# A change to a kernel

A Trainium2 kernel in raw Bass. Each change is traced through the code before it is run; then its result is given, and at the end why.

## The inputs

From the reference program:

~~~python
kernel_name = 'mk_xattn_ffn_d4_seqx_r8_6f6f52'
~~~

The reference program's inputs, by name, type and shape:

~~~text
x: float32 [4, 256, 256]
ctx_2048: float32 [4, 256, 256]
mask_BxSx4224_bf0: bool [4, 256, 528]
L0_xattn_Wq: float32 [256, 256]
L0_xattn_Wk: float32 [64, 256]
L0_xattn_Wv: float32 [64, 256]
L0_xattn_Wfc: float32 [256, 256]
L0_xattn_bfc: float32 [256]
L0_ffn_gate_w: float32 [256, 8]
L0_ffn_w1: float32 [8, 256, 128]
L0_ffn_b1: float32 [8, 128]
L0_ffn_w2: float32 [8, 128, 256]
L0_ffn_b2: float32 [8, 256]
L0_ffn_shared_w1: float32 [256, 256]
L0_ffn_shared_b1: float32 [256]
L0_ffn_shared_w2: float32 [256, 256]
L0_ffn_shared_b2: float32 [256]
L1_xattn_wq: float32 [256, 256]
L1_xattn_wk: float32 [256, 256]
L1_xattn_wv: float32 [256, 256]
L1_xattn_wo: float32 [256, 256]
L1_ffn_w1: float32 [1024, 256]
L1_ffn_w2: float32 [256, 1024]
L2_xattn_Wq: float32 [256, 256]
L2_xattn_Wk: float32 [256, 256]
L2_xattn_Wv: float32 [256, 256]
L2_ffn_W_fc: float32 [1024, 256]
L2_ffn_W_proj: float32 [256, 1024]
L3_xattn_Wq: float32 [256, 256]
L3_xattn_bq: float32 [256]
L3_xattn_Wkv: float32 [256, 512]
L3_xattn_bkv: float32 [512]
L3_xattn_Wp: float32 [256, 256]
L3_xattn_bp: float32 [256]
L3_ffn_router_w: float32 [256, 8]
L3_ffn_w1: float32 [8, 256, 1024]
L3_ffn_w2: float32 [8, 512, 256]
L3_ffn_w_gate: float32 [256, 1024]
L3_ffn_w_up: float32 [256, 1024]
L3_ffn_w_down: float32 [1024, 256]
~~~

## The kernel

This version passes the check below. Parts that the changes do not touch are left out, as marked.

~~~python
from contextlib import ExitStack
import numpy as np
import concourse.bass as bass
from concourse import mybir
F32 = mybir.dt.float32
BF16 = mybir.dt.bfloat16
I16 = mybir.dt.int16
U32 = mybir.dt.uint32
I32 = mybir.dt.int32
ACT = mybir.ActivationFunctionType
ALU = mybir.AluOpType
AX = mybir.AxisListType
P = 128
BATCH, SEQ, D = 4, 256, 256
TOK = BATCH * SEQ
NT = TOK // P
NC = D // P
HALF = TOK // 2
PARTS = 3
# ... lines 20 to 23 left out
        self.nc, self.ctx, self.serial, self.used = nc, ctx, 0, []
        self.X = self.sb(ctx, "X", [P, NT, D], F32)
        self.XN = self.sb(ctx, "XN", [P, NT, D], F32)
        self.XT = self.sb(ctx, "XT", [P, NC, TOK], F32)
# ... lines 28 to 34 left out
        self.PS = ctx.enter_context(nc.psum_tensor("PS", [P, 8, 512], F32))
        self.out_stored = nc.alloc_semaphore("out_stored")
        self.xs_cleared = nc.alloc_semaphore("xs_cleared")
    def sb(self, ctx, name, shape, dt):
        self.serial += 1
        return ctx.enter_context(self.nc.sbuf_tensor(f"sb_{name}_{self.serial}", shape, dt))
    def sem(self, name):
        self.serial += 1
        handle = self.nc.alloc_semaphore(f"{name}_{self.serial}")
        self.used.append(handle)
        return handle
# ... lines 46 to 48 left out
            def _(pool):
                for handle in self.used[0::5]:
                    pool.sem_clear(handle)
            @block.sync
            def _(sp):
                for handle in self.used[1::5]:
                    sp.sem_clear(handle)
            @block.scalar
            def _(act):
                for handle in self.used[2::5]:
                    act.sem_clear(handle)
            @block.vector
            def _(dve):
                for handle in self.used[3::5]:
                    dve.sem_clear(handle)
            @block.tensor
            def _(pe):
                for handle in self.used[4::5]:
                    pe.sem_clear(handle)
# ... lines 68 to 70 left out
    def bank(self, b):
        return self.PS[:, b, :]
    def bank_bf16(self, b):
        return self.PS[:, b, :].bitcast(BF16)
class Chain:
    def __init__(self, eng, sem):
        self.eng, self.sem, self.n = eng, sem, 0
    def __call__(self, ins):
        self.n += 1
        ins.then_inc(self.sem, 1)
        self.eng.wait_ge(self.sem, self.n)
# ... lines 82 to 88 left out
            def _(sp):
                sp.dma_start(core.X[:, :, :], dram["x"].rearrange("(t p) d -> p t d", p=P)).then_inc(loaded, 16)
                sp.wait_ge(loaded, 16)
            @block.gpsimd
            def _(pool):
                pool.memset(core.identf[:, :], 0.0).then_inc(zeroed, 1)
                pool.wait_ge(zeroed, 1)
                pool.affine_select(out=core.identf[:, :], in_=core.identf[:, :], compare_op=ALU.not_equal,
                                   fill=1.0, base=0, pattern=[[-1, P]], channel_multiplier=1).then_inc(made, 1)
                pool.iota(iota_i[:, :], pattern=[[1, 8]], base=0, channel_multiplier=0).then_inc(iota_done, 1)
            @block.vector
            def _(dve):
                dve.wait_ge(made, 1)
                dve.tensor_copy(core.identb[:, :], core.identf[:, :])
                dve.wait_ge(iota_done, 1)
                dve.tensor_copy(core.iota8[:, :], iota_i[:, :])
# ... lines 105 to 111 left out
def layer_norm(core, weights, ahead=None, ahead_features=None):
# ... lines 113 to 120 left out
        RS = core.sb(ctx, "ln_rs", [P, NT], F32)
# ... lines 122 to 126 left out
            def _(sp):
                for dst, src in weights:
                    sp.dma_start(dst, src).then_inc(loaded, 16)
                if weights:
                    sp.wait_ge(loaded, 16 * len(weights))
# ... lines 132 to 153 left out
            def _(act):
                act.wait_ge(var, 1)
                act.activation(SD[:, :], VE[:, :], ACT.Sqrt).then_inc(std, 1)
                act.wait_ge(shift, 1)
                for t in range(1, NT, 2):
                    act.activation(core.XN[:, t, :], core.X[:, t, :], ACT.Identity, bias=SH[:, t:t + 1],
                                   scale=RS[:, t:t + 1]).then_inc(normed_a, 1)
                for half in range(2):
                    dst, src = features(half, 0)
                    act.wait_ge(transposed, 2 * half + 1)
                    act.activation(dst, src, ACT.Copy)
# ... lines 165 to 193 left out
            def _(sp):
                sp.dma_start(BB[:, :], bias_dram.partition_broadcast(P)).then_inc(loaded, 16)
# ... lines 196 to 215 left out
            def _(act):
                for half in range(2):
                    act.wait_ge(transposed, 2 * half + 1)
                    act.activation(core.XT[:, 0, half * HALF:(half + 1) * HALF], core.bank(2 * half),
                                   ACT.Copy).then_inc(evacuated, 1)
# ... lines 221 to 235 left out
def split_store(core, jobs):
    nc = core.nc
    units = []
# ... lines 239 to 243 left out
    high, rest, middle, low, transposed, ev_a, ev_v = (core.sem(n) for n in (
        "high", "rest", "middle", "low", "transposed", "ev_a", "ev_v"))
    split_jobs = [n for n, j in enumerate(jobs) if j[2] == PARTS]
    RING = 6
    stored = [core.sem(f"stored{i}") for i in range(RING)]
    with ExitStack() as ctx:
        PT, R = {}, {}
# ... lines 251 to 299 left out
            def _(sp):
                for u, (n, i, c, m, store) in enumerate(units):
                    sp.wait_ge((ev_a, ev_v)[u % 2], u // 2 + 1)
                    sp.dma_start(store(i, c), TB[0:m, u % RING, :]).then_inc(stored[u % RING], 16)
                for r in range(min(RING, len(units))):
                    sp.wait_ge(stored[r], 16 * ((len(units) - 1 - r) // RING + 1))
def attention_l0(core, Wq, Wk, Wv, VE, q8, k8, ones_dram, scale, prefetch):
# ... lines 307 to 310 left out
    units = [("k", 0, KD, th) for th in range(2)] + [("q", c, P, th) for c in range(NC) for th in range(2)]
    NU = len(units)
# ... lines 313 to 339 left out
     scored, exped, mixed, summed, turned, inverted, normed) = (core.sem(n) for n in names)
# ... lines 341 to 343 left out
    with ExitStack() as ctx:
        QP = core.sb(ctx, "q_parts", [P, NC, PARTS, TOK], BF16)
        KP = core.sb(ctx, "k_parts", [KD, PARTS, TOK], BF16)
        R = core.sb(ctx, "rest", [P, NU, HALF], F32)
# ... lines 348 to 351 left out
        NP = core.sb(ctx, "negmax_parts", [P, 2, NT // 2, PARTS, PER], BF16)
# ... lines 353 to 360 left out
        with nc.Block() as block:
# ... lines 362 to 415 left out
            def _(pe):
# ... lines 417 to 458 left out
                for u, (name, oc, m, th) in enumerate(units):
                    Wm, src = (Wk, core.CT) if name == "k" else (Wq, core.XT)
# ... lines 461 to 506 left out
            def _(pool):
# ... lines 508 to 515 left out
                for n in range(HALVES):
# ... lines 517 to 521 left out
                    part_of = [NP[:, h, :, i, :] for i in range(PARTS)]
# ... lines 523 to 566 left out
            def _(dve):
                def find_max(m):
                    g, b, j = m // MAXES, m % MAXES // PER, m % PER
                    dve.wait_ge(max_scored, m + 1)
                    dve.tensor_reduce(NM[:, g, 2 * b:2 * b + 2, j:j + 1],
                                      core.bank(shared_bank(("max", m))).rearrange("p (u k) -> p u k", k=SEQ),
                                      axis=AX.X, op=ALU.max, negate=True).then_inc(maxed, 1)
# ... lines 574 to 584 left out
                for n in range(NU + 1):
                    if n < NU:
                        m = units[n][2]
                        dve.wait_ge(high, n + 1)
                        dve.tensor_tensor(R[0:m, n, :], core.PS[0:m, n, :], part(n, 0), ALU.subtract).then_inc(rest, 1)
                    if n >= 1:
                        u, m = n - 1, units[n - 1][2]
                        dve.wait_ge(middle, u + 1)
                        dve.tensor_tensor(part(u, 2), R[0:m, u, :], part(u, 1), ALU.subtract).then_inc(low, 1)
# ... lines 594 to 597 left out
                for kind, i in shared:
                    if kind == "max":
                        find_max(i)
                    elif kind == "turn":
                        norm(i)
def project_features(pe, core, src, Wm, oc, th, bank):
    for c in range(NC):
# ... lines 605 to 611 stand in the diff
    RK, ROWS = PARTS * PR, 96
    ERING, MIX_LAG, LAG, VW = 4, 2, 4, 16
    STEPS = 2 * BATCH
    units = [(name, oc, th) for oc in range(NC) for name in ("k", "q") for th in range(2)]
    NU = len(units)
# ... lines 617 to 622 stand in the diff
    (q_projected, v_projected, squared, meaned, rooted, inverted, scaled, high, rest, middle,
     low, eps_set, mean_in, padded, cleared, ones, v_out, zeroed, stored_q0, stored_1,
     scored, exped, mixed, summed, turned, divided, normed) = (core.sem(n) for n in names)
    stored_k0 = [core.sem(f"stored_k0_{i}") for i in range(PARTS)]
    q_in, k_in = ([core.sem(f"{n}{i}") for i in range(RING)] for n in ("q_in", "k_in"))
    with ExitStack() as ctx:
        VE = core.sb(ctx, "L2VE", [P, NT, 32, VW], F32)
        QP = core.sb(ctx, "q_parts", [P, NC, PARTS, TOK], BF16)
        KP = core.sb(ctx, "k_parts", [P, NC, PARTS, TOK], BF16)
        BM = core.sb(ctx, "block_mean", [P, P], F32)
        EP = core.sb(ctx, "rms_eps", [P, 1], F32)
        N = core.sb(ctx, "rms_normed", [P, 2, HALF], F32)
        R = core.sb(ctx, "rest", [P, 2, HALF], F32)
# ... lines 636 to 642 left out
        def raw(u):
            name, oc, th = units[u]
            return core.bank(raw_bank[(name, oc)] + th)
        def part(u, i):
# ... lines 647 to 652 stand in the diff
                def store(T, dst, oc, i, last, stored):
                    sp.wait_ge((high, middle, low)[i], last + 1)
                    sp.dma_start(dst[32 * oc:32 * oc + 32, i], T[:, oc, i, :]).then_inc(stored, 16)
                def load_k(g, r):
                    sp.dma_start(K[PR * r:PR * (r + 1), g % RING, :],
                                 k8[R8 * g:R8 * (g + 1), r].rearrange("d j t -> d (j t)").unsqueeze(1).to_broadcast(
                                     [R8, PARTS, PER * TOK])).then_inc(k_in[g % RING], 16)
                def load_q(g, r):
                    sp.dma_start(Q[PR * r:PR * (r + 1), g % RING, :],
                                 q8[R8 * g:R8 * (g + 1)].rearrange("d i j t -> (d i) (j t)")
# ... lines 663 to 669 left out
                sp.dma_start(BM[:, :], block_mean).then_inc(mean_in, 16)
                sp.dma_start(K[RK:ROWS, :, :].rearrange("p r t -> p (r t)"), zeros).then_inc(padded, 16)
                sp.dma_start(Q[RK:ROWS, :, :].rearrange("p r t -> p (r t)"), zeros).then_inc(padded, 16)
                for i in range(PARTS):
                    store(KP, k8, 0, i, 1, stored_k0[i])
                for i in range(PARTS):
                    store(QP, q8, 0, i, 3, stored_q0)
                    sp.wait_ge(stored_k0[i], 16)
                    load_k(0, i)
                sp.wait_ge(stored_q0, 16 * PARTS)
# ... lines 680 to 683 left out
                for i in range(PARTS):
                    store(KP, k8, 1, i, 5, stored_1)
                for i in range(PARTS):
                    store(QP, q8, 1, i, 7, stored_1)
                for g in range(RING, GROUPS):
# ... lines 689 to 694 stand in the diff
                    pe.wait_ge(squared, u + 1)
                    if u >= 2:
                        pe.wait_ge(rooted, u - 1)
                    pe.matmul(core.bank(mean_bank(u)), BM[:, :], SQ[:, u % 2, :], start=True, stop=True
                              ).then_inc(meaned, 1)
                def mix(s):
                    g, b, kt = steps[s]
                    pe.wait_ge(exped, s + 1)
                    if kt == 0 and s // 2 >= 2:
                        pe.wait_ge(summed, s // 2 - 1)
# ... lines 705 to 709 left out
                def turn(g):
                    pe.wait_ge(summed, BATCH * (g + 1))
# ... lines 712 to 761 left out
            def _(pool):
                pool.memset(EP[:, :], eps).then_inc(eps_set, 1)
                pool.memset(VE[:, :, :, :], 0.0).then_inc(cleared, 1)
                pool.wait_ge(cleared, 1)
                pool.memset(VE[:, :, :, 8], 1.0).then_inc(ones, 1)
# ... lines 767 to 773 stand in the diff
                        pool.tensor_tensor(piece(core.X), piece(core.X), piece(core.XN), ALU.add)
            @block.scalar
            def _(act):
                act.wait_ge(eps_set, 1)
                for n in range(NU + 3):
                    if n < NU:
                        name, oc, th = units[n]
                        if name == "q":
                            act.wait_ge(q_projected, 2 * oc + th + 1)
                        if n >= 2:
                            act.wait_ge(meaned, n - 1)
                        act.activation(SQ[:, n % 2, :], raw(n), ACT.Square).then_inc(squared, 1)
                    if 1 <= n <= NU:
                        u = n - 1
                        act.wait_ge(meaned, u + 1)
                        if u >= 2:
                            act.wait_ge(scaled, u - 1)
                        act.activation(SD[:, u % 2, :], core.bank(mean_bank(u)), ACT.Sqrt, bias=EP[:, 0:1]
                                       ).then_inc(rooted, 1)
# ... lines 793 to 808 left out
            def _(dve):
# ... lines 810 to 825 left out
                for n in range(1, NU + 2):
                    if n <= NU:
                        u = n - 1
                        dve.wait_ge(rooted, u + 1)
                        dve.reciprocal(SD[:, u % 2, :], SD[:, u % 2, :]).then_inc(inverted, 1)
                        dve.wait_ge(inverted, u + 1)
                        dve.tensor_tensor(N[:, u % 2, :], raw(u), SD[:, u % 2, :], ALU.mult).then_inc(scaled, 1)
                    if n >= 2:
# ... lines 834 to 837 left out
                        dve.tensor_tensor(R[:, u % 2, :], N[:, u % 2, :], part(u, 0), ALU.subtract).then_inc(rest, 1)
                    if n == NU:
                        dve.wait_ge(ones, 1)
                        values(0, 6)
# ... lines 842 to 850 stand in the diff
                    dve.tensor_copy(OS[:, g % 2, b * SEQ:(b + 1) * SEQ], core.PS[:, 4 + n % 2, 0:SEQ]).then_inc(summed, 1)
                    if g >= 1 and b == 2:
                        norm(g - 1)
                norm(GROUPS - 1)
def moe_gelu(core, ctx, W1, W2, B1, B2, GW):
    nc = core.nc
    E, EX = 8, 10
    logits, taken, vmax, diff, ex, gated, turned, turned_out, up, acted, down, added, biased = (core.sem(n) for n in (
        "logits", "taken", "vmax", "diff", "ex", "gated", "turned", "turned_out", "up", "acted", "down", "added",
        "biased"))
    units = [(e, th) for e in range(EX) for th in range(2)]
    NU = len(units)
# ... lines 863 to 870 left out
    H = core.sb(ctx, "hidden", [P, 2, HALF], F32)
    with nc.Block() as block:
        @block.tensor
        def _(pe):
            def go_down(u):
# ... lines 876 to 911 left out
        def _(act):
            act.wait_ge(diff, 1)
            act.activation(EG[:, :], DF[:, :], ACT.Exp).then_inc(ex, 1)
            for u, (e, th) in enumerate(units):
                act.wait_ge(up, u + 1)
                if u >= 2:
                    act.wait_ge(down, u - 1)
                act.activation(H[:, u % 2, :], core.bank(u % 4), ACT.Gelu, bias=B1[:, e:e + 1]).then_inc(acted, 1)
            act.wait_ge(turned, 1)
            act.activation(GT[0:EX, :], core.PS[0:EX, 0:2, :].rearrange("p b n -> p (b n)"), ACT.Copy
                           ).then_inc(turned_out, 1)
        @block.vector
        def _(dve):
            chain = Chain(dve, core.sem("dve_chain"))
# ... lines 926 to 978 left out
    BEFORE = core.sb(ctx, "before", [P, P], F32)
# ... lines 980 to 1020 left out
    chain = Chain(nc.vector, core.sem("dve_chain"))
# ... lines 1022 to 1064 left out
def moe_silu(core, ctx, W1, WGU, WD, GW, xs, ys, out):
    nc = core.nc
    HID, HC = 512, 4
# ... lines 1068 to 1070 left out
    units = ([("shared", 0, t) for t in range(NT)] + [("block", None, b) for b in range(BLOCKS)]
             + [("shared", 1, t) for t in range(NT)])
    NU = len(units)
# ... lines 1074 to 1077 left out
    H = core.sb(ctx, "hidden", [P, 2, HID], F32)
# ... lines 1079 to 1082 left out
    (scattered, x_turned, x_out, up, silued, hidden, h_turned, h_out, down, y_out, merged) = (
        core.sem(n) for n in ("scattered", "x_turned", "x_out", "up", "silued", "hidden", "h_turned", "h_out",
                              "down", "y_out", "merged"))
# ... lines 1086 to 1108 left out
        def _(sp):
            sp.wait_ge(scattered, 16 * 2 * NT)
            for b in range(BLOCKS):
                if b >= XRING:
                    sp.wait_ge(x_turned, b - XRING + 1)
                sp.dma_start(XB[:, b % XRING, :], xs[b * P:(b + 1) * P, :]).then_inc(x_in[b % XRING], 16)
            for t in range(NT):
                sp.wait_ge(merged, 2 * (t + 1))
                sp.dma_start(out[t * P:(t + 1) * P, :], core.X[:, t, :]).then_inc(core.out_stored, 16)
            sp.wait_ge(core.out_stored, 16 * NT)
# ... lines 1119 to 1239 left out
def attention_l1(core, dram, Wq, Wk, Wv, Wo, xs):
    nc = core.nc
    scale = 1.0 / np.sqrt(D).item()
    with ExitStack() as ctx:
# ... lines 1244 to 1258 left out
            def _(sp):
                sp.dma_start(VC[:, :, :], dram["ctx"].rearrange("(t p) d -> p t d", p=P)).then_inc(vc_in, 16)
                sp.wait_ge(vc_in, 16)
                sp.dma_start(xs, dram["zero_row"].to_broadcast([xs.shape[0], D])).then_inc(core.xs_cleared, 16)
# ... lines 1263 to 1292 left out
            def _(act):
                for n, dst, src in copies():
                    if n % 2 == 0:
                        act.wait_ge(projected, n + 1)
                        act.activation(dst, src, ACT.Copy).then_inc(copied_a, 1)
            @block.vector
            def _(dve):
                for n, dst, src in copies():
                    if n % 2 == 1:
                        dve.wait_ge(projected, n + 1)
                        dve.tensor_copy(dst, src).then_inc(copied_v, 1)
        scored, maxed, biased, exped, inverted, normed, turned, turned_out, mixed, mixed_out, projected, added = (
            core.sem(n) for n in ("scored", "maxed", "biased", "exped", "inverted", "normed", "turned", "turned_out",
                                  "mixed", "mixed_out", "projected", "added"))
        with nc.Block() as block:
# ... lines 1308 to 1373 left out
            def _(dve):
# ... lines 1375 to 1379 left out
                def add(u):
# ... lines 1381 to 1400 left out
def ffn_ternary(core, W1, W2):
    nc = core.nc
    HID = 4 * D
    HC = HID // P
    with ExitStack() as ctx:
# ... lines 1406 to 1417 left out
        H = core.sb(ctx, "h_all", [P, NT, HID], F32)
# ... lines 1419 to 1436 left out
        absd, summed, means, inverted, rooted, squared, ready, turned = (core.sem(n) for n in (
            "absd", "summed", "means", "inverted", "rooted", "squared", "ready", "turned"))
        with nc.Block() as block:
# ... lines 1440 to 1457 left out
            def _(pe):
                pe.wait_ge(absd, 2)
                pe.wait_ge(summed, 1)
                pe.matmul(core.PS[:, 0, 0:2], ONES[:, :], AS[:, :], start=True, stop=True).then_inc(means, 1)
                pe.wait_ge(ready, 1)
                for c in range(NC):
                    for t in range(NT):
                        ins = pe.transpose(core.bank_bf16(1 + c)[:, t * P:(t + 1) * P],
                                           XQ[:, t, c * P:(c + 1) * P], core.identb[:, :])
                    ins.then_inc(turned, 1)
            @block.vector
            def _(dve):
                chain = Chain(dve, core.sem("dve_chain"))
                dve.memset(ONES[:, :], 1.0).then_inc(summed, 1)
                chain(dve.tensor_reduce(st["mx"][:, :], core.XN[:, :, :], axis=AX.X, op=ALU.max,
                                        apply_absolute_value=True))
# ... lines 1474 to 1489 left out
        up, once, twice, weights, squared, squared_v, maxed, rooted, rounded, quant, turned, turned_out, down, added = (
            core.sem(n) for n in ("up", "once", "twice", "weights", "squared", "squared_v", "maxed", "rooted",
                                  "rounded", "quant", "turned",
                                  "turned_out", "down", "added"))
        with nc.Block() as block:
# ... lines 1495 to 1550 left out
            def _(dve):
                chain = Chain(dve, core.sem("dve_chain"))
                ternary(dve, chain, 1, W2, T2).then_inc(weights, 1)
                for t in range(NT):
# ... lines 1555 to 1561 left out
                    dve.tensor_reduce(st["mx2"][:, t:t + 1], H[:, t, :], axis=AX.X, op=ALU.max,
                                      apply_absolute_value=True).then_inc(maxed, 1)
                dve.wait_ge(maxed, NT)
                dve.wait_ge(rooted, 1)
                quant_scales(chain, st["n2"][:, :], st["mx2"][:, :], st["r2"][:, :], st["am2"][:, :],
                             st["ia2"][:, :], st["f2"][:, :], st["deq2"][:, :], HID, WM[:, 1:2])
                for t in range(NT + 2):
                    if t < NT:
                        dve.tensor_scalar(H[:, t, :], H[:, t, :], st["f2"][:, t:t + 1], MAGIC,
                                          ALU.mult, ALU.add).then_inc(rounded, 1)
# ... lines 1572 to 1574 left out
                        dve.tensor_scalar(HQ[:, t % 2, :], H[:, t, :], -MAGIC, None, ALU.add).then_inc(quant, 1)
                    if t >= 2:
                        u = t - 2
                        dve.wait_ge(down, u + 1)
                        dve.scalar_tensor_tensor(out=core.X[:, u, :], in0=core.PS[:, 6 + u % 2, 0:D],
                                                 scalar=st["deq2"][:, u:u + 1], in1=core.X[:, u, :],
                                                 op0=ALU.mult, op1=ALU.add).then_inc(added, 1)
def ffn_relu2(core, W1, W2):
# ... lines 1583 to 1705 stand in the diff
                for n, (th, k) in enumerate(units):
                    pool.wait_ge(quart, n + 1)
                    if k == 0:
                        pool.tensor_copy(SUM[:, th, :], S4[:, n % 2, :]).then_inc(pooled, 1)
                    else:
                        pool.wait_ge(pooled, n)
# ... lines 1712 to 1771 stand in the diff
    QS = 1.0 / 127.0
    with ExitStack() as ctx:
        QF = core.sb(ctx, "l3_qf", [P, NT, D], F32)
        TQ = core.sb(ctx, "l3_q_ratio", [P, NT, D], F32)
# ... lines 1776 to 1785 left out
        projected, copied, k_copied, magic, q_inverse, q_ratio, v_out, v_inverse, vq, turned = (core.sem(n) for n in (
# ... lines 1787 to 1808 left out
            def _(pool):
                pool.memset(MG[:, 0:1], MAGIC)
                pool.memset(MG[:, 1:2], -MAGIC).then_inc(magic, 1)
                pool.wait_ge(q_inverse, 1)
                pool.tensor_tensor(heads(TQ[:, :, :]), heads(QF[:, :, :]),
                                   IQ[:, :].unsqueeze(2).to_broadcast([P, NT * HEADS, HD]), ALU.mult
                                   ).then_inc(q_ratio, 1)
# ... lines 1816 to 1834 left out
                chain = Chain(dve, core.sem("dve_chain"))
# ... lines 1836 to 1861 left out
def attention_l3(core, qs, ks, VI, SQS, prefetch):
# ... lines 1863 to 1867 left out
    RING, SRING, ERING = 4, 3, 4
    PER, BRING, TRING, LAG = 2, 3, 5, 9
    units = [(h, t) for h in range(HEADS) for t in range(NT)]
    NU = len(units)
# ... lines 1872 to 1875 left out
    prefetched, cleared, scored, maxed, biased, exped, cast_p, cast_v, mixed, inverted, normed = (core.sem(n) for n in (
        "prefetched", "cleared", "scored", "maxed", "biased", "exped", "cast_p", "cast_v", "mixed", "inverted", "normed"))
    with ExitStack() as ctx:
# ... lines 1879 to 1887 left out
        S = lambda u: core.PS[:, 2 * (u % SRING):2 * (u % SRING) + 2, :].rearrange("p b n -> p (b n)")
# ... lines 1889 to 1895 left out
        with nc.Block() as block:
# ... lines 1897 to 1924 left out
            def cast(eng, u):
# ... lines 1926 to 1931 left out
            def _(pool):
                pool.memset(K[:, :, :].bitcast(F32), 0.0).then_inc(cleared, 1)
                for n in range(NU + 2):
                    if n < NU:
                        h, t = units[n]
                        pool.wait_ge(maxed, n + 1)
                        pool.tensor_scalar(NB[:, n:n + 1], NM[:, n:n + 1], scale_of(h, t), LN255,
                                           ALU.mult, ALU.add).then_inc(biased, 1)
                    if n >= 2 and by_pool[n - 2]:
                        cast(pool, n - 2).then_inc(cast_p, 1)
# ... lines 1942 to 1969 left out
            def _(act):
                for n in range(NU):
                    h, t = units[n]
                    act.wait_ge(biased, n + 1)
                    if n >= ERING:
                        wait_cast(act, n - ERING)
                    act.activation(E[:, n % ERING, :], S(n), ACT.Exp, bias=NB[:, n:n + 1], scale=scale_of(h, t),
                                   accum_out=ZS[:, n:n + 1]).then_inc(exped, 1)
# ... lines 1978 to 1997 left out
def layers_kernel(nc, dram, scratch, out):
    with ExitStack() as ctx:
        core = Core(nc, ctx)
        slot = [0]
        def place(specs):
            W = core.W[slot[0] % 2]
            slot[0] += 1
            at, views, loads = 0, {}, []
# ... lines 2006 to 2019 left out
        w, loads = place([(n, dram[n]) for n in ("L0WqT", "L0WkT", "L0WvT", "L0WfcT")])
# ... lines 2021 to 2023 left out
        w_next, loads = place([("L0gate", dram["L0gate"])])
        with ExitStack() as c0:
# ... lines 2026 to 2046 left out
            w_next, loads = place([(n, dram[n]) for n in ("L1wqT", "L1wkT", "L1wvT", "L1woT")])
# ... lines 2048 to 2050 left out
        w = w_next
        w_next, loads = place([(n, dram[n]) for n in ("L1w1T", "L1w2T")])
        layer_norm(core, loads)
        attention_l1(core, dram, w["L1wqT"], w["L1wkT"], w["L1wvT"], w["L1woT"], scratch["xs"])
        core.recycle()
        w = w_next
        w_next, loads = place([(n, dram[n]) for n in ("L2WqT", "L2WkT", "L2WvT")])
        layer_norm(core, loads)
# ... lines 2059 to 2073 stand in the diff
        W1 = core.sb(ctx, "L3w1", [P, 8, NC * 2 * 512], F32)
        prefetch = [(W1[:, e, c * 4 * D:(c + 1) * 4 * D], dram["L3w1"][e, c * P:(c + 1) * P, :])
                    for e in range(8) for c in range(NC)]
        prefetch += [(core.W2E[:, e, :].rearrange("p (c n) -> p c n", n=D), dram["L3w2"][e].rearrange(
            "(c p) n -> p c n", p=P)) for e in range(8)]
        with ExitStack() as c4:
# ... lines 2080 to 2106 left out
        def _(dve):
            for c in range(NC):
                dve.tensor_scalar(Wm[:, c, :], Wm[:, c, :], SV[:, c:c + 1], None, ALU.mult)
def kernel(**inputs):
# ... lines 2111 to 2117 left out
    by_group = np.arange(D).reshape(8, 4, 8).transpose(0, 2, 1).ravel()
    feature = np.arange(P)
    block_mean = ((feature[:, None] // 32 == feature // 32) & (feature[:, None] % 4 == feature % 4)) / 8
    arrays = {
        "block_mean": block_mean.astype(np.float32), "zero_rows": np.zeros((24, 12 * TOK), ml_dtypes.bfloat16),
        "ones": np.ones((PARTS, 4 * TOK), ml_dtypes.bfloat16),
        "x": a["x"].reshape(TOK, D), "ctx": a["ctx_2048"].reshape(TOK, D), "ctxT": a["ctx_2048"].reshape(TOK, D).T,
        "L0WqT": a["L0_xattn_Wq"][by_group].T, "L0WkT": a["L0_xattn_Wk"].T, "L0WvT": a["L0_xattn_Wv"].T,
        "L0WfcT": a["L0_xattn_Wfc"].T, "L0bfc": a["L0_xattn_bfc"],
        "L0gate": a["L0_ffn_gate_w"], "L0w1": a["L0_ffn_w1"], "L0b1T": a["L0_ffn_b1"].T, "L0w2": a["L0_ffn_w2"],
        "L0b2": a["L0_ffn_b2"], "L0sw1": a["L0_ffn_shared_w1"], "L0sb1T": a["L0_ffn_shared_b1"].reshape(2, P).T,
        "L0sw2": a["L0_ffn_shared_w2"], "L0sb2": a["L0_ffn_shared_b2"].reshape(1, D),
        "zero_row": np.zeros((1, D), np.float32),
# ... lines 2131 to 2137 stand in the diff
        "L3router": a["L3_ffn_router_w"], "L3w1": a["L3_ffn_w1"], "L3w2": a["L3_ffn_w2"],
        "L3wg": a["L3_ffn_w_gate"], "L3wu": a["L3_ffn_w_up"], "L3wd": a["L3_ffn_w_down"],
    }
    arrays = {k: np.ascontiguousarray(v) for k, v in arrays.items()}
    dram = {k: nc.dram_tensor(k, v.shape, mybir.dt.from_np(v.dtype), kind="ExternalInput").ap()
# ... lines 2143 to 2152 left out
~~~

## The check

Each version is built for the chip and then run in the instruction-level simulator with its race detector on. The run must end, and the outputs must be finite and agree with the reference within bounds. A version can fail by a data race, a semaphore race, a deadlock, NaN or inf, wrong values, a read of memory that it has not written, or a refusal by the build. The simulator fills memory that was never written with NaN and refuses most reads of bytes that still belong to an earlier tile.

## Change 1, to the kernel above

~~~diff
--- before.py
+++ after.py
@@ -605,7 +605,7 @@
         ins = pe.matmul(core.bank(bank), Wm[:, c, oc * P:(oc + 1) * P], src[:, c, th * HALF:(th + 1) * HALF],
                         start=(c == 0), stop=(c == NC - 1))
     return ins
-def attention_l2(core, Wq, Wv, q8, k8, block_mean, zeros, eps, scale):
+def attention_l2(core, Wq, Wv, q8, k8, block_mean, zeros, eps, scale, ffn_weights):
     nc = core.nc
     GROUPS, PER, R8, RING = 8, 4, 8, 3
     PR = PARTS * R8
@@ -617,6 +617,9 @@
     raw_bank = {("k", 0): 4, ("q", 0): 0, ("k", 1): 6, ("q", 1): 4}
     steps = [(g, b, kt) for g in range(GROUPS) for b in range(BATCH) for kt in range(2)]
     NS = len(steps)
+    GROUP, LIMIT, QUARTER, FIRST_PAIR = 64, 0.5 + 2.0 ** -9, 512, (7, 18)
+    cast, reduced, scaled_w, above, below, signed, weighted, w_turned = (core.sem(n) for n in (
+        "cast", "reduced", "scaled_w", "above", "below", "signed", "weighted", "w_turned"))
     names = ("q_projected", "v_projected", "squared", "meaned", "rooted", "inverted", "scaled", "high", "rest", "middle",
              "low", "eps_set", "mean_in", "padded", "cleared", "ones", "v_out", "zeroed", "stored_q0", "stored_1",
              "scored", "exped", "mixed", "summed", "turned", "divided", "normed")
@@ -647,6 +650,12 @@
             name, oc, th = units[u]
             return (KP if name == "k" else QP)[:, oc, i, th * HALF:(th + 1) * HALF]
         mean_bank = lambda u: 2 + u % 2
+        flat = lambda T: T.rearrange("p c i t -> p (c i t)")
+        by_group = lambda T: T.rearrange("p (g e) -> p g e", e=GROUP)
+        WB, ABOVE, BELOW = (flat(QP[:, :, :, :])[:, 4 * QUARTER * i:4 * QUARTER * (i + 1)] for i in range(3))
+        QW, QWT = (flat(KP[:, :, :, :])[:, 4 * QUARTER * i:4 * QUARTER * (i + 1)] for i in range(2))
+        GS = core.sb(ctx, "group_sum", [P, 32], F32)
+        SC = core.sb(ctx, "group_scale", [P, 32], BF16)
         with nc.Block() as block:
             @block.sync
             def _(sp):
@@ -689,6 +698,9 @@
                     if g == 4:
                         sp.wait_ge(stored_1, 16 * 2 * PARTS)
                     load(g)
+                for i in range(2):
+                    sp.wait_ge(weighted, i + 1)
+                    sp.dma_start_transpose(QWT.rearrange("p (b n) -> p b n", n=P), QW).then_inc(w_turned, 16)
             @block.tensor
             def _(pe):
                 def mean(u):
@@ -767,7 +779,41 @@
                 for u in range(NU):
                     pool.wait_ge(middle, u + 1)
                     pool.tensor_tensor(part(u, 2), R[:, u % 2, :], part(u, 1), ALU.subtract).then_inc(low, 1)
+                def cast_weights(i):
+                    if i == 0:
+                        for stored in stored_k0:
+                            pool.wait_ge(stored, 16)
+                        pool.wait_ge(stored_q0, 16 * PARTS)
+                        pool.wait_ge(stored_1, 16 * 2 * PARTS)
+                    else:
+                        pool.wait_ge(below, 4 * i)
+                    pool.tensor_copy(WB, ffn_weights[i].rearrange("p a b -> p (a b)")).then_inc(cast, 1)
+                def sign_weights(i):
+                    pool.wait_ge(below, 4 * (i + 1))
+                    pool.tensor_tensor(ABOVE, ABOVE, BELOW, ALU.subtract).then_inc(signed, 1)
+                    if i:
+                        pool.wait_ge(w_turned, 16 * i)
+                def weight_signs(i):
+                    pool.wait_ge(signed, i + 1)
+                    pool.tensor_tensor(by_group(QW), by_group(ABOVE), SC[:, :].unsqueeze(2).to_broadcast([P, 32, GROUP]),
+                                       ALU.mult).then_inc(weighted, 1)
+                def widen(i):
+                    pool.wait_ge(w_turned, 16 * (i + 1))
+                    pool.tensor_copy(ffn_weights[i].rearrange("p a b -> p (a b)"), QWT)
                 for g in range(GROUPS):
+                    if g == 1:
+                        cast_weights(0)
+                    if g == 2:
+                        sign_weights(0)
+                        weight_signs(0)
+                        cast_weights(1)
+                    if g == 4:
+                        widen(0)
+                    if g == 5:
+                        sign_weights(1)
+                        weight_signs(1)
+                    if g == 7:
+                        widen(1)
                     for half in range(2):
                         piece = lambda T: T[:, 4 * half:4 * half + 4, PER * R8 * g:PER * R8 * (g + 1)]
                         pool.wait_ge(normed, 2 * g + half + 1)
@@ -842,9 +888,38 @@
                 values(1, 4)
                 dve.wait_ge(v_out, 2)
                 dve.memset(core.PS[:, 4:6, 0:SEQ], 0.0).then_inc(zeroed, 1)
+                def quantise_weights(i, m):
+                    part_of = lambda T, k: T[:, k * QUARTER:(k + 1) * QUARTER]
+                    if m < 4:
+                        if m == 0:
+                            dve.wait_ge(cast, i + 1)
+                        dve.tensor_reduce(GS[:, 8 * m:8 * m + 8], by_group(part_of(WB, m)), axis=AX.X, op=ALU.add,
+                                          apply_absolute_value=True).then_inc(reduced, 1)
+                    elif m == 4:
+                        dve.wait_ge(reduced, 4 * (i + 1))
+                        if i:
+                            dve.wait_ge(weighted, i)
+                        dve.tensor_scalar(SC[:, :], GS[:, :], 1.0 / GROUP, 1e-8, ALU.mult, ALU.max).then_inc(scaled_w, 1)
+                    else:
+                        k = (m - 5) % 4
+                        dve.wait_ge(scaled_w, i + 1)
+                        S = SC[:, 8 * k:8 * k + 8].unsqueeze(2).to_broadcast([P, 8, GROUP])
+                        if m < 9:
+                            dve.scalar_tensor_tensor(out=by_group(part_of(ABOVE, k)), in0=S, scalar=LIMIT,
+                                                     in1=by_group(part_of(WB, k)), op0=ALU.mult, op1=ALU.is_lt
+                                                     ).then_inc(above, 1)
+                        else:
+                            dve.wait_ge(above, 4 * (i + 1))
+                            dve.scalar_tensor_tensor(out=by_group(part_of(BELOW, k)), in0=S, scalar=-LIMIT,
+                                                     in1=by_group(part_of(WB, k)), op0=ALU.mult, op1=ALU.is_gt
+                                                     ).then_inc(below, 1)
                 for s in range(1, NS, 2):
                     g, b, kt = steps[s]
                     n = s // 2
+                    for i in range(2):
+                        for m in range(2 * (n - FIRST_PAIR[i]), 2 * (n - FIRST_PAIR[i]) + 2):
+                            if 0 <= m < 13:
+                                quantise_weights(i, m)
                     if b == 0 and g >= 2:
                         dve.wait_ge(turned, 2 * (g - 1))
                     dve.wait_ge(mixed, s + 1)
@@ -1583,123 +1658,68 @@
     nc = core.nc
     HID = 4 * D
     HC = HID // P
-    GROUP = 64
-    LIMIT = 0.5 + 2.0 ** -9
     EPS = float(np.finfo(np.float32).eps)
+    up_weights = W1.rearrange("p k (c n) -> p k c n", c=NC)
+    down_weights = W2.rearrange("p c (k n) -> p c k n", k=HC)
+    names = ("up", "relued", "squared", "quart", "pooled", "meaned", "eps_added", "rooted", "inverted", "down",
+             "one_made")
+    (up, relued, squared, quart, pooled, meaned, eps_added, rooted, inverted, down,
+     one_made) = (core.sem(n) for n in names)
+    units = [(th, k) for th in range(2) for k in range(HC)]
+    NU = len(units)
+    down_bank = lambda t: core.PS[:, 3 + t // 2, (t % 2) * D:(t % 2 + 1) * D] if t < 4 else core.PS[
+        :, (2, 5, 6, 7)[t - 4], 0:D]
     with ExitStack() as ctx:
-        Q1 = core.sb(ctx, "grp_w1", [P, NC, HID], BF16)
-        Q2 = core.sb(ctx, "grp_w2", [P, HC, D], BF16)
-        XP = core.sb(ctx, "xparts", [P, PARTS, NC, TOK], BF16)
-        with ExitStack() as prep:
-            BLK = core.sb(prep, "blk", [P, P], BF16)
-            WB, WA, SC = ([core.sb(prep, f"{n}{i}", [P, 2048], BF16) for i in range(2)]
-                          for n in ("w_bf16", "w_abs", "scale"))
-            ABOVE, BELOW = (core.sb(prep, n, [P, 2048], BF16) for n in ("above", "below"))
-            REST = core.sb(prep, "x_rest", [P, NC, TOK], F32)
-            cast, absd, means, blocked, x1, xrest, x2 = (core.sem(n) for n in (
-                "cast", "absd", "means", "blocked", "x1", "xrest", "x2"))
-            with nc.Block() as block:
-                @block.tensor
-                def _(pe):
-                    pe.wait_ge(blocked, 1)
-                    for i in range(2):
-                        pe.wait_ge(absd, i + 1)
-                        for n in range(4):
-                            ins = pe.matmul(core.bank(4 * i + n), BLK[:, :], WA[i][:, n * 512:(n + 1) * 512],
-                                            start=True, stop=True)
-                        ins.then_inc(means, 1)
-                @block.scalar
-                def _(act):
-                    for i, Wm in enumerate((W1, W2)):
-                        act.activation(WB[i][:, :], Wm.rearrange("p a b -> p (a b)"), ACT.Copy).then_inc(cast, 1)
-                        act.wait_ge(cast, i + 1)
-                        act.activation(WA[i][:, :], WB[i][:, :], ACT.Abs).then_inc(absd, 1)
-                        if i == 0:
-                            act.activation(XP[:, 0], core.XT[:, :, :], ACT.Copy).then_inc(x1, 1)
-                    act.wait_ge(xrest, 1)
-                    act.activation(XP[:, 1], REST[:, :, :], ACT.Copy).then_inc(x2, 1)
-                @block.gpsimd
-                def _(pool):
-                    pool.wait_ge(x1, 1)
-                    pool.tensor_tensor(REST[:, :, :], core.XT[:, :, :], XP[:, 0], ALU.subtract).then_inc(xrest, 1)
-                    pool.wait_ge(x2, 1)
-                    pool.tensor_tensor(XP[:, 2], REST[:, :, :], XP[:, 1], ALU.subtract)
-                @block.vector
-                def _(dve):
-                    chain = Chain(dve, core.sem("dve_chain"))
-                    chain(dve.memset(BLK[:, :], 0.0))
-                    dve.memset(BLK[0:GROUP, 0:GROUP], 1.0 / GROUP)
-                    dve.memset(BLK[GROUP:P, GROUP:P], 1.0 / GROUP).then_inc(blocked, 1)
-                    for i, T in enumerate((Q1, Q2)):
-                        dve.wait_ge(means, i + 1)
-                        chain(dve.tensor_scalar(SC[i][:, :], core.PS[:, 4 * i:4 * i + 4, :].rearrange(
-                            "p b n -> p (b n)"), 1e-8, None, ALU.max))
-                        dve.scalar_tensor_tensor(out=ABOVE[:, :], in0=SC[i][:, :], scalar=LIMIT, in1=WB[i][:, :],
-                                                 op0=ALU.mult, op1=ALU.is_lt)
-                        chain(dve.scalar_tensor_tensor(out=BELOW[:, :], in0=SC[i][:, :], scalar=-LIMIT,
-                                                       in1=WB[i][:, :], op0=ALU.mult, op1=ALU.is_gt))
-                        chain(dve.tensor_tensor(BELOW[:, :], ABOVE[:, :], BELOW[:, :], ALU.subtract))
-                        chain(dve.tensor_tensor(T[:, :, :].rearrange("p a b -> p (a b)"), BELOW[:, :], SC[i][:, :],
-                                                ALU.mult))
-        R3 = 3
-        HP = core.sb(ctx, "hparts", [P, 2, PARTS, HC, HALF], BF16)
         R = core.sb(ctx, "relu", [P, 2, HALF], F32)
-        H = core.sb(ctx, "h2", [P, R3, HALF], F32)
-        DR = core.sb(ctx, "h_rest", [P, R3, HALF], F32)
+        H = core.sb(ctx, "h", [P, 2, HC, HALF], F32)
         S4 = core.sb(ctx, "h_sq", [P, 2, HALF], F32)
         SUM = core.sb(ctx, "h_sq_sum", [P, 2, HALF], F32)
         ONE = core.sb(ctx, "one_col", [P, 1], F32)
         MS = core.sb(ctx, "ms", [P, NT], F32)
         RS = core.sb(ctx, "rs", [P, NT], F32)
-        names = ("up", "relued", "squared", "p1", "rest", "p2", "p3", "quart", "summed", "meaned", "rooted",
-                 "inverted", "pooled", "down", "one_made")
-        up, relued, squared, p1, rest, p2, p3, quart, summed, meaned, rooted, inverted, pooled, down, one_made = (
-            core.sem(n) for n in names)
-        units = [(th, k) for th in range(2) for k in range(HC)]
-        NU = len(units)
-        URING = 3
-        down_bank = lambda t: core.PS[:, 3 + t // 2, (t % 2) * D:(t % 2 + 1) * D] if t < 4 else core.PS[
-            :, (5, 6, 7, 1)[t - 4], 0:D]
         with nc.Block() as block:
             @block.tensor
             def _(pe):
                 def go_up(n):
                     th, k = units[n]
-                    if n >= URING:
-                        pe.wait_ge(relued, n - URING + 1)
-                    m = 0
+                    if n >= 2:
+                        pe.wait_ge(relued, n - 1)
                     for c in range(NC):
-                        for i in range(PARTS):
-                            ins = pe.matmul(core.bank(n % URING), Q1[:, c, k * P:(k + 1) * P],
-                                            XP[:, i, c, th * HALF:(th + 1) * HALF],
-                                            start=(m == 0), stop=(m == NC * PARTS - 1))
-                            m += 1
+                        ins = pe.matmul(core.bank(n % 2), up_weights[:, k, c, :],
+                                        core.XT[:, c, th * HALF:(th + 1) * HALF], start=(c == 0), stop=(c == NC - 1))
                     ins.then_inc(up, 1)
                 def go_down(t, k):
-                    th, j = t // 4, t % 4
-                    for i in range(PARTS):
-                        ins = pe.matmul(down_bank(t), HP[:, th, i, k, j * P:(j + 1) * P],
-                                        Q2[:, k, :], start=(k == 0 and i == 0), stop=(k == HC - 1 and i == PARTS - 1))
-                    return ins
-                for n in range(HC + 4):
+                    return pe.matmul(down_bank(t).rearrange("p (c n) -> p c n", c=NC),
+                                     H[:, t // 4, k, (t % 4) * P:(t % 4 + 1) * P], down_weights[:, :, k, :],
+                                     start=(k == 0), stop=(k == HC - 1))
+                def mean(th):
+                    pe.wait_ge(pooled, HC * (th + 1))
+                    for j in range(4):
+                        ins = pe.matmul(core.PS[:, th, j:j + 1], SUM[:, th, j * P:(j + 1) * P], ONE[:, :],
+                                        start=True, stop=True)
+                    ins.then_inc(meaned, 1)
+                for n in range(HC + 2):
                     go_up(n)
-                pe.wait_ge(p3, HC)
+                pe.wait_ge(squared, HC)
                 for j in range(4):
                     for k in range(HC):
-                        go_down(j, k)
-                    go_up(HC + 4 + j)
-                pe.wait_ge(relued, NU)
+                        ins = go_down(j, k)
+                    ins.then_inc(down, 1)
+                    go_up(HC + 2 + j)
+                for n in range(HC + 6, NU):
+                    go_up(n)
+                pe.wait_ge(relued, NU - 1)
+                pe.wait_ge(one_made, 1)
+                mean(0)
                 for k in range(HC):
-                    pe.wait_ge(p3, HC + k + 1)
+                    pe.wait_ge(squared, HC + k + 1)
                     for t in range(4, 8):
                         ins = go_down(t, k)
-                ins.then_inc(down, 1)
-                pe.wait_ge(one_made, 1)
-                pe.wait_ge(pooled, NU)
-                for t in range(NT):
-                    ins = pe.matmul(core.PS[:, 2, t:t + 1], SUM[:, t // 4, (t % 4) * P:(t % 4 + 1) * P], ONE[:, :],
-                                    start=True, stop=True)
-                ins.then_inc(summed, 1)
+                        if k == HC - 1:
+                            ins.then_inc(down, 1)
+                    if k == HC - 3:
+                        pe.wait_ge(relued, NU)
+                        mean(1)
             @block.gpsimd
             def _(pool):
                 pool.memset(ONE[:, :], 1.0).then_inc(one_made, 1)
@@ -1712,60 +1732,42 @@
                         pool.tensor_tensor(SUM[:, th, :], SUM[:, th, :], S4[:, n % 2, :], ALU.add).then_inc(pooled, 1)
             @block.scalar
             def _(act):
-                for n in range(NU + 2):
+                def root(th):
+                    T = slice(4 * th, 4 * th + 4)
+                    act.wait_ge(eps_added, th + 1)
+                    act.activation(RS[:, T], MS[:, T], ACT.Sqrt).then_inc(rooted, 1)
+                for n in range(NU + 1):
                     if n < NU:
                         act.wait_ge(up, n + 1)
                         if n >= 2:
                             act.wait_ge(squared, n - 1)
-                        act.activation(R[:, n % 2, :], core.bank(n % URING), ACT.Relu).then_inc(relued, 1)
-                    if 1 <= n <= NU:
+                        act.activation(R[:, n % 2, :], core.bank(n % 2), ACT.Relu).then_inc(relued, 1)
+                    if n >= 1:
                         u = n - 1
                         th, k = units[u]
                         act.wait_ge(squared, u + 1)
-                        act.activation(HP[:, th, 0, k, :], H[:, u % R3, :], ACT.Copy).then_inc(p1, 1)
                         if u >= 2:
                             act.wait_ge(pooled, u - 1)
-                        act.activation(S4[:, u % 2, :], H[:, u % R3, :], ACT.Square).then_inc(quart, 1)
-                    if n >= 2:
-                        u = n - 2
-                        th, k = units[u]
-                        act.wait_ge(rest, u + 1)
-                        act.activation(HP[:, th, 1, k, :], DR[:, u % R3, :], ACT.Copy).then_inc(p2, 1)
-                act.wait_ge(meaned, 1)
-                act.activation(RS[:, :], MS[:, :], ACT.Sqrt).then_inc(rooted, 1)
+                        act.activation(S4[:, u % 2, :], H[:, th, k, :], ACT.Square).then_inc(quart, 1)
+                root(0)
+                root(1)
             @block.vector
             def _(dve):
-                for n in range(NU + 2):
-                    if n < NU:
-                        dve.wait_ge(relued, n + 1)
-                        if n >= R3:
-                            dve.wait_ge(quart, n - R3 + 1)
-                            dve.wait_ge(rest, n - R3 + 1)
-                        dve.tensor_tensor(H[:, n % R3, :], R[:, n % 2, :], R[:, n % 2, :], ALU.mult
-                                          ).then_inc(squared, 1)
-                    if 1 <= n <= NU:
-                        u = n - 1
-                        th, k = units[u]
-                        dve.wait_ge(p1, u + 1)
-                        if u >= R3:
-                            dve.wait_ge(p3, u - R3 + 1)
-                        dve.tensor_tensor(DR[:, u % R3, :], H[:, u % R3, :], HP[:, th, 0, k, :], ALU.subtract
-                                          ).then_inc(rest, 1)
-                    if n >= 2:
-                        u = n - 2
-                        th, k = units[u]
-                        dve.wait_ge(p2, u + 1)
-                        dve.tensor_tensor(HP[:, th, 2, k, :], DR[:, u % R3, :], HP[:, th, 1, k, :], ALU.subtract
-                                          ).then_inc(p3, 1)
-                dve.wait_ge(summed, 1)
-                dve.tensor_scalar(MS[:, :], core.PS[:, 2, 0:NT], 1.0 / HID, EPS, ALU.mult, ALU.add).then_inc(meaned, 1)
-                dve.wait_ge(rooted, 1)
-                dve.reciprocal(RS[:, :], RS[:, :]).then_inc(inverted, 1)
-                dve.wait_ge(inverted, 1)
-                dve.wait_ge(down, 1)
-                for t in range(NT):
-                    dve.scalar_tensor_tensor(out=core.X[:, t, :], in0=down_bank(t), scalar=RS[:, t:t + 1],
-                                             in1=core.X[:, t, :], op0=ALU.mult, op1=ALU.add)
+                for n, (th, k) in enumerate(units):
+                    dve.wait_ge(relued, n + 1)
+                    dve.tensor_tensor(H[:, th, k, :], R[:, n % 2, :], R[:, n % 2, :], ALU.mult).then_inc(squared, 1)
+                for th in range(2):
+                    T = slice(4 * th, 4 * th + 4)
+                    dve.wait_ge(meaned, th + 1)
+                    dve.tensor_scalar(MS[:, T], core.PS[:, th, 0:4], 1.0 / HID, EPS, ALU.mult, ALU.add
+                                      ).then_inc(eps_added, 1)
+                    dve.wait_ge(rooted, th + 1)
+                    dve.reciprocal(RS[:, T], RS[:, T]).then_inc(inverted, 1)
+                    dve.wait_ge(inverted, th + 1)
+                    for t in range(4 * th, 4 * th + 4):
+                        dve.wait_ge(down, t + 1)
+                        dve.scalar_tensor_tensor(out=core.X[:, t, :], in0=down_bank(t), scalar=RS[:, t:t + 1],
+                                                 in1=core.X[:, t, :], op0=ALU.mult, op1=ALU.add)
 def quantise_l3(core, Wq, Wv, bq, bk, bv, QI, KF, VI, SQS, SV):
     nc = core.nc
     HEADS, HD = 16, 16
@@ -2059,15 +2061,15 @@
         ffn_ternary(core, w["L1w1T"], w["L1w2T"])
         core.recycle()
         w = w_next
-        w_next, loads = place([(n, dram[n]) for n in ("L2W1T", "L2W2T")])
+        w_next, loads = place([(n, dram[n]) for n in ("L2W1", "L2W2")])
         layer_norm(core, loads, ahead_features=w["L2WkT"])
         attention_l2(core, w["L2WqT"], w["L2WvT"], scratch["q2"], scratch["k2"], dram["block_mean"], dram["zero_rows"],
-                     1e-6, 8 ** -0.5)
+                     1e-6, 8 ** -0.5, (w_next["L2W1"], w_next["L2W2"]))
         core.recycle()
         w = w_next
         w_next, loads = place([(n, dram[n]) for n in ("L3Wq", "L3Wk", "L3Wv", "L3Wp", "L3bq", "L3bk", "L3bvT")])
         layer_norm(core, loads)
-        ffn_relu2(core, w["L2W1T"], w["L2W2T"])
+        ffn_relu2(core, w["L2W1"], w["L2W2"])
         core.recycle()
         w = w_next
         layer_norm(core, [], w["L3Wk"])
@@ -2131,7 +2133,7 @@
         "L1wqT": a["L1_xattn_wq"].T, "L1wkT": a["L1_xattn_wk"].T, "L1wvT": a["L1_xattn_wv"].T,
         "L1woT": a["L1_xattn_wo"].T, "L1w1T": a["L1_ffn_w1"].T, "L1w2T": a["L1_ffn_w2"].T,
         "L2WqT": a["L2_xattn_Wq"][by_group].T, "L2WkT": wkv[0::2][by_group].T, "L2WvT": wkv[1::2].T,
-        "L2W1T": a["L2_ffn_W_fc"].T, "L2W2T": a["L2_ffn_W_proj"].T,
+        "L2W1": a["L2_ffn_W_fc"], "L2W2": a["L2_ffn_W_proj"],
         "L3Wq": a["L3_xattn_Wq"], "L3Wk": l3kv[:, :D], "L3Wv": l3kv[:, D:], "L3Wp": a["L3_xattn_Wp"],
         "L3bq": np.broadcast_to(a["L3_xattn_bq"], (P, D)), "L3bk": np.broadcast_to(l3b[:D], (P, D)),
         "L3bvT": l3b[D:].reshape(NC, P).T, "L3bp": a["L3_xattn_bp"],
~~~

### Trace

1. Hunks in order.
 - `attention_l2` gains `ffn_weights`, and eight semaphores `cast` to `w_turned`.
 - WB, ABOVE and BELOW alias QP. QW and QWT alias KP. GS and SC are new.
 - SP gains two `dma_start_transpose` calls. Pool gains cast, sign, weight and widen steps at g=1,2,4,5,7. DVE gains `quantise_weights` in its pair loop.
 - `ffn_relu2` loses the prep block and the HP, DR, XP, Q1 and Q2 buffers. It keeps H whole, runs fp32 matmuls, and changes its PSUM banks and counts.
 - The callers and arrays use `L2W1` and `L2W2`, untransposed.

2. Do the aliases fit? QP holds 2*3*1024 = 6144 bf16 per partition. WB, ABOVE and BELOW take 2048 each, exactly 6144. QW and QWT take 4096 of KP's 6144. GS adds 128 bytes and SC 64. The ffn buffers shrink: H is 32 KiB and HP was 48 KiB, with XP and the rest gone.

3. Is QP/KP still in use when `cast_weights(0)` writes WB? Pool first waits for each `stored_k0` at 16, `stored_q0` at 48 and `stored_1` at 96. `stored_1` receives three KP and three QP stores, 6*16 = 96, so the count is full. Each store follows high, middle or low for its units. The PE-side loads take `k8` and `q8` from DRAM. The low parts read part 1 on pool itself, and DVE's part 0 reads precede middle. The aliases are free.

4. DVE schedule. n = s//2 runs 0..31 with g = n//4. For i=0: n=7 does m=0,1; n=9 m=4,5; n=11 m=8,9; n=13 m=12. For i=1 the same runs from n=18 to 24.
 `dve.wait_ge(cast, 1)` at n=7 needs pool past g=0, that is `normed` 2. norm(0) is called at g=1, b=2, n=6, before n=7. The SP stores for oc 1 stand before the RING load loop. No cycle there.

5. Pool at g=2 starts after norm(1) (n=10) and waits `below` 4, given at n=13; DVE needs nothing from pool between. Then signed 1, weighted 1, cast 2. DVE at n=18 waits cast 2: pool needs nothing later than n=13 for it. At n=20, m=4 waits `weighted` 1, already due. Pool g=4 follows norm(3) at n=18 and waits w_turned 16. SP reaches the transpose after load(7); its ring waits are in omitted lines, but they concern PE's progress, and DVE through n=24 needs only cast 2 and weighted 1. Pool g=5 follows norm(4) at n=22 and waits `below` 8, given at n=24. g=7 waits w_turned 32. Every wait has its source earlier.

6. Hazards among the quantise buffers.
 - GS: m=4 waits reduced 4(i+1). For i=1 the rewrite of GS follows `wait_ge(scaled_w, 1)` in i=0.
 - SC: read by DVE and by `weight_signs(0)`; the rewrite waits `weighted` 1, which follows below 4.
 - WB: the second cast comes after `below` 4. m>=9 waited `above` 4, so all its readers are finished.
 - ABOVE/BELOW: i=1 writes follow the weighted 1 wait. The in-place subtract is closed by `signed` before pool rereads; the Trainium skill warns that Pool instructions are no barrier between cores, but here each partition stays on its core and a wait exists anyway.

7. Transposes. QW is read after `weighted`. Pool rewrites it only after w_turned 16. QWT is read by `widen(0)` without an increment, then rewritten by the second transpose after weighted 2. Could widen(0) still be reading? Each Q7 takes its shares in turn, and weighted 2 comes from a later pool instruction whose completion needs all eight cores, so widen(0) is done.
 Form: 2-byte, SBUF destination, 128 partitions, on SP, as the DMA page requires. No other transposing stream appears in the printed lines.

8. Layout. `L2W1` is 1024x256, so a [P,8,256] view with flat column k*256+c*128+p. Block b=2k+c transposes to QWT[p,b,n] = W[k*128+n, c*128+p]. `"p k (c n) -> p k c n"` then gives contraction d on partitions and hidden n as columns, matching XT[:, c]. `L2W2` is 256x1024, [P,2,1024]; b=8c+k gives W[c*128+n, k*128+p], and `down_weights[:, :, k, :]` is [P,2,128] for output feature c*128+n. The view's chunking is in `place`, omitted; L1w2T (1024x256) is loaded by the same call. The new axis order rests on the transpose placing 128-column blocks in b.

9. Arithmetic. Groups of 64 lie on the reduced axis, now free. The sum of |bf16| in fp32 times 1/64, max 1e-8, rounded to bf16, equals the old mean path apart from fp32 summation order. in0*LIMIT < in1 gives ABOVE and in0*-LIMIT > in1 gives BELOW, as before. Sign times scale is exact in bf16. GS is F32, so no low-precision accumulation.

10. Do the weights exist when cast? The loads go through `layer_norm(core, loads, ...)`, whose SP waits `loaded`. The slot differs from the L2Wq one, since `place` alternates. widen writes after the cast's reads, through the below wait.

11. `ffn_relu2`, PE. go_up covers 0..9, 10..13, 14..15: 16 units. Bank n%2 is reused after relued n-1, the ACT read of n-2. Entry to go_down waits squared 8; up is already at 10, so relu 0..7 can proceed. n=10 needs relued 9, with up 9 given. No block.
 R: ACT at n waits squared n-1. S4: waits pooled u-1. H is never reused.

12. PSUM. Banks 3 and 4 hold t=0..3, two per bank; t0 ends all k before t1 starts, so a cleared flag hurts no open group. Banks 2,5,6,7 hold t=4..7, one each, interleaved in k safely. mean(0) writes bank 0 after relued 15, where n=14 was the last bank 0 unit; n=15 is in bank 1. mean(1) writes bank 1 after relued 16 at k=5, with pooled 16 depending on nothing PE owes after up 16. DVE reads bank 0 only after meaned 1, when PE writes 2,5,6,7 or 1. DVE reads banks 3 and 4 later still. DVE at t=4 waits down 5: PE has left bank 2.

13. Tail. eps_added 1, rooted 1, inverted 1 for slice 0:4, then 2 for 4:8. ACT's root(1) touches other columns than DVE's. down reaches 8: four in the j loop, four at k=7. `SUM[:, 0]` is final at pooled 8, and ONE is covered by `one_made`. The new fp32 stationary and moving operands are both F32. No name of the removed block stays in use.

14. Weighing. No fault follows from the printed lines. The riskiest access is the second transpose's write of QWT over `widen(0)`'s read, closed by `sp.wait_ge(weighted, i + 1)`. The remaining doubt is the 3-D destination form of the transpose, and the hidden `place` and SP ring lines. The forecast is a pass.

Verdict before the run: it passes the check (chance of passing: 83 in 100).

### Result

The version passed the check. It also gave the right result on a Trainium2 chip.

## Why change 1 passed

A near version deadlocked:

~~~text
DeadlockException: Deadlock detected!
simulate(): machine quiescent with 62 timeline(s) still parked — deadlock:
  core 0 I-4608: parked on SemWait { wait: SyncWait { sync_type: semaphore, id: 136, ant_name: Some("scored_304"), wait_mode: sem_ge_imm, wait_value: Some(40), wait_reg: None }, receive_overhead_ns: 0 }
  core 0 I-5041: parked on SemWait { wait: SyncWait { sync_type: semaphore, id: 139, ant_name: Some("summed_307"), wait_mode: sem_ge_imm, wait_value: Some(14), wait_reg: None }, receive_overhead_ns: 29 }
[cut]
~~~

From that version to this one:

~~~diff
--- before.py
+++ after.py
@@ -618,5 +618,5 @@
     steps = [(g, b, kt) for g in range(GROUPS) for b in range(BATCH) for kt in range(2)]
     NS = len(steps)
-    GROUP, LIMIT, QUARTER, FIRST_PAIR = 64, 0.5 + 2.0 ** -9, 512, 7
+    GROUP, LIMIT, QUARTER, FIRST_PAIR = 64, 0.5 + 2.0 ** -9, 512, (7, 18)
     cast, reduced, scaled_w, above, below, signed, weighted, w_turned = (core.sem(n) for n in (
         "cast", "reduced", "scaled_w", "above", "below", "signed", "weighted", "w_turned"))
@@ -804,18 +804,19 @@
                     if g == 1:
                         cast_weights(0)
-                    if g == 4:
+                    if g == 2:
                         sign_weights(0)
                         weight_signs(0)
                         cast_weights(1)
-                    if g == 6:
+                    if g == 4:
                         widen(0)
+                    if g == 5:
                         sign_weights(1)
                         weight_signs(1)
+                    if g == 7:
+                        widen(1)
                     for half in range(2):
                         piece = lambda T: T[:, 4 * half:4 * half + 4, PER * R8 * g:PER * R8 * (g + 1)]
                         pool.wait_ge(normed, 2 * g + half + 1)
                         pool.tensor_tensor(piece(core.X), piece(core.X), piece(core.XN), ALU.add)
-                    if g == 6:
-                        widen(1)
             @block.scalar
             def _(act):
@@ -888,6 +889,5 @@
                 dve.wait_ge(v_out, 2)
                 dve.memset(core.PS[:, 4:6, 0:SEQ], 0.0).then_inc(zeroed, 1)
-                def quantise_weights(m):
-                    i, m = m // 13, m % 13
+                def quantise_weights(i, m):
                     part_of = lambda T, k: T[:, k * QUARTER:(k + 1) * QUARTER]
                     if m < 4:
@@ -917,7 +917,8 @@
                     g, b, kt = steps[s]
                     n = s // 2
-                    if FIRST_PAIR <= n < FIRST_PAIR + 13:
-                        quantise_weights(2 * (n - FIRST_PAIR))
-                        quantise_weights(2 * (n - FIRST_PAIR) + 1)
+                    for i in range(2):
+                        for m in range(2 * (n - FIRST_PAIR[i]), 2 * (n - FIRST_PAIR[i]) + 2):
+                            if 0 <= m < 13:
+                                quantise_weights(i, m)
                     if b == 0 and g >= 2:
                         dve.wait_ge(turned, 2 * (g - 1))
~~~

The easiest place to break was the order in which DVE and Pool wait on each other. `dve.wait_ge(cast, i + 1)` needs `cast_weights(1)`, and Pool reaches that only after `pool.wait_ge(normed, 2 * g + half + 1)` for earlier groups, which DVE itself feeds.

In this version the second set starts at n=18. `if g == 2:` needs only normed 4, from norm(1) at n=10, and `below` 4, from n=13. Both come before n=18.

In the near version `FIRST_PAIR` was 7 for one run of 26 steps. At n=13 DVE took m=12 and then m=13, which is i=1, m=0, and so waited for cast 2. Pool cast the second set under `if g == 4:`, after normed 8, from norm(3) at n=18. It was stuck at g=2, since norm(2) comes at n=14.

DVE had then given 13 `summed` increments (n=0 to 12). The message's wait for 14 on `summed_307` fits this. It is likely PE's `pe.wait_ge(summed, s // 2 - 1)` at pair 15; the printed part does not name DVE's or Pool's wait. The rule comes from the code: an in-order queue cannot wait for what its own later instructions enable.

The trace in hindsight. The forecast was right. Steps 4 and 5 decided it: they place cast 2 after norm(1) at n=10 and `below` 4 at n=13, ahead of DVE's wait at n=18. That is the very order the near version lacked. Step 14 ranked the second transpose over `widen(0)` as riskiest; the near run shows the cast order was at least as fragile. Step 5 on the SP ring waits, and step 8 on the chunking in `place`, rested on left-out lines. The passing run and the correct chip result settle those doubts, along with the 3-D destination of the transpose.

To carry over. When side work is threaded into two engines' loops at fixed trips, tabulate for each cross wait the trip at which it is issued and the trip at which its increment becomes possible, including the unrelated waits that the giving engine must pass first.
